# A change to a kernel

A Trainium2 kernel in raw Bass. Each change is traced through the code before it is run; then its result is given, and at the end why.

## The inputs

From the reference program:

~~~python
kernel_name = 'mk_vit_tower_d1_tok_img1024_r4_2f1231'
~~~

The reference program's inputs, by name, type and shape:

~~~text
x: float32 [16, 3, 96, 96]
L0_tok_W: float32 [256, 768]
L0_tok_b: float32 [256]
L0_tok_cls_token: float32 [1, 1, 256]
L0_tok_pos_embedding: float32 [1, 37, 256]
L0_attn_Wq: float32 [256, 1024]
L0_attn_Wk: float32 [256, 512]
L0_attn_Wv: float32 [256, 512]
L0_attn_Wo: float32 [1024, 256]
L0_ffn_shared_up: float32 [2, 128, 256]
L0_ffn_shared_down: float32 [2, 256, 128]
L0_ffn_routed_up: float32 [16, 128, 256]
L0_ffn_routed_down: float32 [16, 256, 128]
L0_ffn_router_w: float32 [16, 256]
~~~

## The kernel

This version passes the check below. Parts that the changes do not touch are left out, as marked.

~~~python
from contextlib import ExitStack
import concourse.bass as bass
from concourse import mybir
F32 = mybir.dt.float32
F32R = mybir.dt.float32r
BF16 = mybir.dt.bfloat16
ALU = mybir.AluOpType
ACT = mybir.ActivationFunctionType
AX_X = mybir.AxisListType.X
P = 128
IMAGES, PATCHES, TOKENS = 16, 36, 37
HALVES = 2
HT = IMAGES // HALVES * TOKENS
T = IMAGES * TOKENS
GROUPS = (3, 3, 2)
NG = HALVES * len(GROUPS)
GN = [g * TOKENS for g in GROUPS] * HALVES
G0 = [sum(GN[:g]) for g in range(NG)]
GMAX = max(GN)
TILES = -(-T // P)
TN = [min(P, T - i * P) for i in range(TILES)]
HID = 256
KH = HID // P
KP = 3 * 16 * 16 // P
# ... lines 25 to 30 stand in the diff
EXPW = KH * P + HID
SPLIT_RING = 4
WARM_UPS = 6
# ... lines 34 to 36 left out
MASKED = -1.0e30
EPS = 1e-5
QKV = (NH + 2 * NKV) * D
CHUNK = 512
# ... lines 41 to 45 left out
SCALE = float(D) ** -0.5
def build(nc, xT, wpT, aux_w, aux_sel, w_qkv, w_o, w_ffn, w_r, cos_t, sin_t, ident_in, mask_in, out):
    outer = ExitStack()
    with outer:
        def sb(name, shape, dt=F32, scope=outer):
# ... lines 51 to 66 stand in the diff
        wo_lo = sb("wo_lo", [P, NH, HID], F32R)
        wr_sb = sb("wr_sb", [P, KH, NROUTED])
        h = sb("h", [P, TILES, HID])
        hn = sb("hn", [P, 2, HID])
        hnT = sb("hnT", [P, KH, T])
        hnT_hi = sb("hnT_hi", [P, KH, T], F32R)
        hnT_lo = sb("hnT_lo", [P, KH, T], F32R)
        v_sb = sb("v_sb", [P, NG, NKV * D])
        stats = sb("stats", [P, 2 * TILES, 6])
        mv = sb("mv", [P, 2 * TILES, 2])
        vare = sb("vare", [P, 2 * TILES])
        lnv = sb("lnv", [P, 2 * TILES])
# ... lines 79 to 85 stand in the diff
        rsum = sb("rsum", [P, TILES])
        rinv = sb("rinv", [P, TILES])
        rlog = sb("rlog", [P, TILES, NROUTED])
        rexp = sb("rexp", [P, TILES, NROUTED + PADS])
        rrest = sb("rrest", [P, TILES, NROUTED + PADS])
        rtop = sb("rtop", [P, TILES, 8])
        gate = sb("gate", [P, TILES, NROUTED])
# ... lines 93 to 98 stand in the diff
        heads_lo = sb("heads_lo", [P, NH, T], F32R, late)
        att = ExitStack()
        wqkv_sb = sb("wqkv_sb", [P, KH, QKV], F32, att)
# ... lines 102 to 108 stand in the diff
        probs = sb("probs", [GMAX, 2, NH, GMAX], F32, att)
        probsT = sb("probsT", [GMAX, 2, NH, GMAX], F32, att)
        att.close()
# ... lines 112 to 115 left out
        act = sb("act", [P, ACT_RING, SPAN], F32, ffn)
        act_hi = sb("act_hi", [P, ACT_RING, SPAN], F32R, ffn)
# ... lines 118 to 124 stand in the diff
        l_aux = sem("l_aux")
        l_const = sem("l_const")
        l_qkv = [sem(f"l_qkv{c}") for c in range(QKV // CHUNK)]
# ... lines 128 to 130 left out
        l_ffn = [sem(f"l_ffn{n}") for n in range(6)]
        s_out = sem("s_out")
# ... lines 133 to 139 stand in the diff
        wo_lo_made = sem("wo_lo_made")
        zeros_made = sem("zeros_made")
        tok_made = sem("tok_made")
        h_kept = sem("h_kept")
# ... lines 144 to 155 left out
        qk_made = sem("qk_made")
        qk_swapped = sem("qk_swapped")
        qk_cos = sem("qk_cos")
        qk_sin = sem("qk_sin")
        qk_roped = sem("qk_roped")
# ... lines 161 to 170 stand in the diff
        pT_kept = sem("pT_kept")
        pv_made = sem("pv_made")
        pv_hi_kept = sem("pv_hi_kept")
        pv_lo_kept = sem("pv_lo_kept")
# ... lines 175 to 195 left out
        y_made = sem("y_made")
        y_added = sem("y_added")
# ... lines 198 to 204 stand in the diff
            else:
                a = KP * P * i + k * TN[i]
            return slice(a, a + TN[i])
        def load_chunk(queue, what, k):
            if what == "wp":
                queue.dma_start(wp_sb[:, k, :], wpT[:, k, :]).then_inc(l_wp[k], 16)
            else:
# ... lines 212 to 226 stand in the diff
            return slice(G0[g], G0[g] + GN[g])
        def half(b):
            return slice(b * HT, (b + 1) * HT)
        def tiles_with(t):
            return -(-t // P)
        def groups_with(t):
            return sum(G0[g] < t for g in range(NG))
        def quad(buf, g, c):
            return buf[0:GN[g], g % 2, QUAD * c:QUAD * c + QUAD, 0:GN[g]]
        def quad_bank(n, g, rows=None):
            return bank[n][0:rows or GN[g], 0:QUAD * GN[g]].rearrange("p (h t) -> p h t", h=QUAD)
        def per_head(buf, g, c):
            return buf[0:GN[g], g, QUAD * c:QUAD * c + QUAD].unsqueeze(2).broadcast_to([GN[g], QUAD, GN[g]])
# ... lines 240 to 260 left out
        def _(sp):
            def load_projection(c):
                cs = slice(c * CHUNK, (c + 1) * CHUNK)
                sp.dma_start(wqkv_sb[:, :, cs], w_qkv[:, c, :, :]).then_inc(l_qkv[c], 16)
            for k in range(KP):
                load_chunk(sp, ("wp", "x")[k % 2], k)
            sp.dma_start(auxs_sb[:], aux_sel).then_inc(l_aux, 16)
            sp.dma_start(ident[:], ident_in).then_inc(l_const, 16)
            load_projection(QKV_ORDER[0])
            sp.dma_start(mask_f[:], mask_in).then_inc(l_const, 16)
            load_projection(QKV_ORDER[1])
            sp.dma_start(cos_sb[:], cos_t).then_inc(l_rope, 16)
            sp.dma_start(sin_sb[:], sin_t).then_inc(l_rope, 16)
            for c in QKV_ORDER[2:]:
# ... lines 275 to 281 stand in the diff
            for n, (a, z) in enumerate(OUT_STORES):
                sp.wait_ge(y_added, ND - NP + n + 1)
                rows = TN[z - 1]
                sp.dma_start(out[a * P:(z - 1) * P + rows, :].rearrange("(i p) c -> p i c", p=rows),
                             h[0:rows, a:z, :]).then_inc(s_out, 16)
            sp.wait_ge(s_out, 16 * len(OUT_STORES))
        @block.gpsimd
        def _(pool):
            def qkv_low(n):
                c = QKV_ORDER[n]
                cs = slice(c * CHUNK, (c + 1) * CHUNK)
                pool.wait_ge(qkv_hi_made, n + 1)
                nc.gpsimd.tensor_tensor(wqkv_lo[:, :, cs], wqkv_sb[:, :, cs], wqkv_hi[:, :, cs].bitcast(F32),
                                        ALU.subtract).then_inc(qkv_lo_made, 1)
            def sine(n):
# ... lines 297 to 304 stand in the diff
                nc.gpsimd.tensor_tensor(quad(probs, g, c), quad(probs, g, c), per_head(sinv, g, c),
                                        ALU.mult).then_inc(sc_norm, 1)
            def low_parts(e):
                pool.wait_ge(l_ffn[e // 3], 16)
                pool.wait_ge(exp_hi_made, e + 1)
                if e == 2:
                    pool.wait_ge(sc_made, 2 * NG)
                nc.gpsimd.tensor_tensor(exp_lo[:, e % SPLIT_RING, :], ffn_sb[:, e, :],
                                        exp_hi[:, e % SPLIT_RING, :].bitcast(F32),
# ... lines 314 to 343 stand in the diff
            for k in range(KP):
                load_chunk(act_e, ("x", "wp")[k % 2], k)
            act_e.dma_start(aux_sb[:], aux_w).then_inc(l_aux, 16)
            for i in range(EARLY, TILES):
                late_x = slice(KP * P * i, KP * (P * i + TN[i]))
                act_e.dma_start(x_sb[:, late_x], xT[:, late_x]).then_inc(l_later_x[i - EARLY], 16)
            def qkv_high(n):
                c = QKV_ORDER[n]
                cs = slice(c * CHUNK, (c + 1) * CHUNK)
                act_e.wait_ge(l_qkv[c], 16)
                nc.scalar.activation(wqkv_hi[:, :, cs], wqkv_sb[:, :, cs], ACT.Copy).then_inc(qkv_hi_made, 1)
            def keep_tokens(i):
                act_e.wait_ge(hn_made, i + 1)
                nc.scalar.activation(h[0:TN[i], i, :], token_bank(i)[0:TN[i], 0:HID], ACT.Copy).then_inc(h_kept, 1)
            def inv_std(n):
                r = slice(0, TN[n % TILES])
                act_e.wait_ge(vare_made, n + 1)
                nc.scalar.activation(lnv[r, n:n + 1], vare[r, n:n + 1], ACT.Ln, scale=-2.0).then_inc(ln_made, 1)
                act_e.wait_ge(ln_made, n + 1)
                nc.scalar.activation(y0[r, n:n + 1], lnv[r, n:n + 1], ACT.Exp, scale=-0.5).then_inc(y0_made, 1)
            def turned_high(n):
# ... lines 365 to 371 stand in the diff
            def keep_turned(n):
                i = n % TILES
                act_e.wait_ge(lo_made, n + 1)
                src = turned_bank(n)[:, 0:KH * TN[i]].rearrange("p (k t) -> p k t", k=KH)
                nc.scalar.activation(hnT[:, :, tile(i)], src, ACT.Copy).then_inc(hnT_kept, 1)
            def wo_high():
                act_e.wait_ge(l_wo, 16)
                nc.scalar.activation(wo_hi[:], wo_sb[:], ACT.Copy).then_inc(wo_hi_made, 1)
            def swap(n):
# ... lines 381 to 400 stand in the diff
                                     ACT.Copy).then_inc(pv_hi_kept, 1)
            def high_parts(e):
                act_e.wait_ge(l_ffn[e // 3], 16)
                if e >= SPLIT_RING:
                    act_e.wait_ge(y_made, drain(e - SPLIT_RING, NP - 1) + 1)
                nc.scalar.activation(exp_hi[:, e % SPLIT_RING, :], ffn_sb[:, e, :], ACT.Copy).then_inc(exp_hi_made, 1)
            def gelu(u):
                e, b = UNITS[u]
                r, n = u % ACT_RING, SPANS[b][1] - SPANS[b][0]
                act_e.wait_ge(up_made, u + 1)
                if u >= ACT_RING:
                    act_e.wait_ge(act_lo_made, u - ACT_RING + 1)
                nc.scalar.activation(act[:, r, 0:n], bank[up_bank(u)][:, 0:n], ACT.Gelu).then_inc(act_made, 1)
                if u >= ACT_RING:
                    act_e.wait_ge(y_made, drained_by(u - ACT_RING))
                nc.scalar.activation(act_hi[:, r, 0:n], bank[up_bank(u)][:, 0:n], ACT.Gelu).then_inc(act_hi_made, 1)
            def router_exp():
                act_e.wait_ge(r_less, 1)
                nc.scalar.activation(rexp[:, :, 0:NROUTED], rlog[:], ACT.Exp).then_inc(r_exp, 1)
# ... lines 420 to 426 left out
            inv_std(2)
# ... lines 428 to 430 left out
            turned_high(2)
            keep_tokens(1)
# ... lines 433 to 517 stand in the diff
            gelu(0)
            turned_high(9)
# ... lines 520 to 524 left out
            high_parts(4)
# ... lines 526 to 554 left out
        def _(dve):
# ... lines 556 to 571 left out
            def norm_apply(n):
# ... lines 573 to 576 left out
                nc.vector.tensor_scalar(vyy[r, one], y0[r, one], y0[r, one], vare[r, one],
                                        ALU.mult, ALU.mult).then_inc(vyy_made, 1)
                dve.wait_ge(vyy_made, n + 1)
                nc.vector.tensor_scalar(rstd[r, one], vyy[r, one], 1.5, y0[r, one],
                                        ALU.add, ALU.mult).then_inc(rstd_made, 1)
# ... lines 582 to 584 left out
                nc.vector.tensor_scalar(hn[r, n % 2, :], normed(n), mv[r, n, 0:1], rstd[r, one],
                                        ALU.subtract, ALU.mult).then_inc(hn_made, 1)
            def turned_low(n):
                i = n % TILES
                dve.wait_ge(hi_made, n + 1)
                src = turned_bank(n)[:, 0:KH * TN[i]].rearrange("p (k t) -> p k t", k=KH)
# ... lines 591 to 608 stand in the diff
                    if n > first:
                        rope_add(n - 1)
                rope_add(last - 1)
# ... lines 612 to 630 stand in the diff
                dve.wait_ge(pv_hi_kept, 2 * g + c + 1)
                hs = slice(QUAD * c, QUAD * c + QUAD)
                nc.vector.tensor_tensor(heads_lo[:, hs, group(g)], quad_bank(c, g, P),
                                        heads_hi[:, hs, group(g)].bitcast(F32), ALU.subtract).then_inc(pv_lo_kept, 1)
            def add_residual(i):
                dve.wait_ge(wo_made, i + 1)
                r = slice(0, TN[i])
                nc.vector.tensor_tensor(h[r, i, :], turned_bank(TILES + i)[r, 0:HID], h[r, i, :],
                                        ALU.add).then_inc(h_added, 1)
            per_expert = [P, TILES, NROUTED]
            def router_less_max():
                logits = bank[7][0:P, 0:TILES * NROUTED].rearrange("p (i r) -> p i r", i=TILES)
                dve.wait_ge(rl_made, TILES)
                nc.vector.tensor_reduce(rmax[:], logits, AX_X, ALU.max).then_inc(r_max, 1)
# ... lines 645 to 674 left out
            def add_expert(e, p):
# ... lines 676 to 683 left out
                for k, i in enumerate(PIECES[p]):
                    r = slice(0, TN[i])
                    y = y_bank(d)[r, k * HID:(k + 1) * HID]
                    if e < NSHARED:
                        last = nc.vector.tensor_tensor(h[r, i, :], y, h[r, i, :], ALU.add)
                    else:
                        one = slice(e - NSHARED, e - NSHARED + 1)
                        last = nc.vector.scalar_tensor_tensor(h[r, i, :], y, gate[r, i, one], h[r, i, :],
                                                              ALU.mult, ALU.add)
                last.then_inc(y_added, 1)
            def make_zeros():
                nc.vector.memset(zeros[:], 0.0).then_inc(zeros_made, 1)
            def split_added():
                dve.wait_ge(l_aux, 32)
                nc.vector.tensor_copy(aux_high[64:128, :], aux_sb[64:128, :]).then_inc(c_aux_high, 1)
                nc.vector.tensor_copy(aux_pick[:].rearrange("p (i t) -> p i t", t=TOKENS),
                                      auxs_sb[:].unsqueeze(1).broadcast_to([P, IMAGES, TOKENS])).then_inc(c_pick, 1)
                nc.vector.tensor_copy(aux_parts[0:64, :], aux_sb[0:64, :]).then_inc(c_aux, 1)
# ... lines 702 to 713 stand in the diff
            def zero_logits():
                dve.wait_ge(pT_kept, 2 * NG)
                nc.vector.memset(bank[7][0:P, 0:TILES * NROUTED], 0.0).then_inc(rl_zeroed, 1)
# ... lines 717 to 724 left out
            turned_low(0)
            norm_stats(3)
            norm_stats(4)
            turned_low(1)
            turned_low(2)
# ... lines 730 to 831 stand in the diff
            norm_apply(8)
            add_residual(4)
            norm_stats(9)
            norm_apply(9)
            turned_low(8)
            turned_low(9)
# ... lines 838 to 914 left out
        def _(pe):
            def three(ps, pairs, more=False):
                for n, (a_hi, a_lo, b_hi, b_lo) in enumerate(pairs):
                    for m, (a, b) in enumerate(((a_hi, b_hi), (a_hi, b_lo), (a_lo, b_hi))):
                        last = nc.tensor.matmul(ps, a, b, start=(n == 0 and m == 0),
                                                stop=(n == len(pairs) - 1 and m == 2 and not more))
                return last
# ... lines 922 to 944 left out
            def turn_norm(n):
                i = n % TILES
                if n == 0:
                    pe.wait_ge(l_const, 32)
                pe.wait_ge(hn_made, n + 1)
                if 2 <= n < TILES:
                    pe.wait_ge(lo_made, n - 1)
                for k in range(KH):
                    last = nc.tensor.transpose(turned_bank(n)[:, k * TN[i]:(k + 1) * TN[i]],
# ... lines 954 to 973 stand in the diff
                    pe.wait_ge(qkv_lo_made, 4)
                if g >= 2:
                    pe.wait_ge(v_kept, g - 1)
                else:
                    pe.wait_ge(h_kept, TILES)
                vs = slice(ROPED * D, QKV)
                three(bank[g % 2][0:GN[g], :],
# ... lines 981 to 1008 stand in the diff
            def attend(g, c):
# ... lines 1010 to 1017 stand in the diff
                        bank[c][:, 2 * j * GN[g]:2 * (j + 1) * GN[g]].rearrange("p (h t) -> p h t", h=2),
                        v_sb[0:GN[g], g, kv * D:(kv + 1) * D],
                        probsT[0:GN[g], g % 2, 2 * kv:2 * kv + 2, 0:GN[g]], start=True, stop=True)
                last.then_inc(pv_made, 1)
            def project_out(i):
# ... lines 1023 to 1029 stand in the diff
                      [(heads_hi[:, k, tile(i)], heads_lo[:, k, tile(i)], wo_hi[:, k, :], wo_lo[:, k, :])
                       for k in range(NH)]).then_inc(wo_made, 1)
            def route(i):
# ... lines 1033 to 1036 left out
                for k in range(KH):
                    last = nc.tensor.matmul(bank[7][0:TN[i], i * NROUTED:(i + 1) * NROUTED], hnT[:, k, tile(i)],
                                            wr_sb[:, k, :], start=(k == 0), stop=(k == KH - 1))
                last.then_inc(rl_made, 1)
# ... lines 1041 to 1054 left out
            def down(e, p):
# ... lines 1056 to 1066 left out
                for k, i in enumerate(PIECES[p]):
                    a = slice(i * P - SPANS[b][0], i * P - SPANS[b][0] + TN[i])
                    last = three(y_bank(d)[0:TN[i], k * HID:(k + 1) * HID],
                                 [(act_hi[:, act_slot(x, b), a], act_lo[:, act_slot(x, b), a],
                                   exp_hi[:, x % SPLIT_RING, KH * P:], exp_lo[:, x % SPLIT_RING, KH * P:]) for x in both])
                last.then_inc(y_made, 1)
# ... lines 1073 to 1078 left out
            turn_norm(0)
            tokens_added(3)
            tokens(4)
# ... lines 1082 to 1157 stand in the diff
            turn_norm(8)
            for n in range(0, 4):
                up(n)
            turn_norm(9)
# ... lines 1162 to 1292 left out
~~~

## The check

Each version is built for the chip and then run in the instruction-level simulator with its race detector on. The run must end, and the outputs must be finite and agree with the reference within bounds. A version can fail by a data race, a semaphore race, a deadlock, NaN or inf, wrong values, a read of memory that it has not written, or a refusal by the build. The simulator fills memory that was never written with NaN and refuses most reads of bytes that still belong to an earlier tile.

## Change 1, to the kernel above

~~~diff
--- before.py
+++ after.py
@@ -25,6 +25,7 @@
 D = 128
 NH, NKV = 8, 4
 ROPED = NH + NKV
+PAIRS = ROPED // 2
 QUAD = 4
 NSHARED, NROUTED, TOPK = 2, 16, 4
 NEXP = NSHARED + NROUTED
@@ -51,16 +52,9 @@
             return scope.enter_context(nc.sbuf_tensor(name, shape, dt))
         def sem(name):
             return outer.enter_context(nc.semaphore(name))
-        aux_sb = sb("aux_sb", [P, HID])
-        aux_parts = sb("aux_parts", [P, HID], F32R)
-        aux_high = sb("aux_high", [P, HID], F32R)
-        auxs_sb = sb("auxs_sb", [P, TOKENS])
-        aux_pick = sb("aux_pick", [P, T], F32R)
         ident = sb("ident", [P, P])
         zeros = sb("zeros", [P, CHUNK], BF16)
-        ident_b = sb("ident_b", [P, P], BF16)
         mask_f = sb("mask_f", [GMAX, GMAX])
-        mask_b = sb("mask_b", [GMAX, QUAD, GMAX], BF16)
         cos_sb = sb("cos_sb", [P, HT])
         sin_sb = sb("sin_sb", [P, HT])
         wo_hi = sb("wo_hi", [P, NH, HID], F32R)
@@ -79,7 +73,7 @@
         y0 = sb("y0", [P, 2 * TILES])
         vyy = sb("vyy", [P, 2 * TILES])
         rstd = sb("rstd", [P, 2 * TILES])
-        smax = sb("smax", [GMAX, NG, NH])
+        slow = sb("slow", [GMAX, NG, NH])
         ssum = sb("ssum", [GMAX, NG, NH])
         sinv = sb("sinv", [GMAX, NG, NH])
         rmax = sb("rmax", [P, TILES])
@@ -93,6 +87,11 @@
         early = ExitStack()
         x_sb = sb("x_sb", [P, KP * T], F32, early)
         wp_sb = sb("wp_sb", [P, KP, HID], F32, early)
+        aux_sb = sb("aux_sb", [P, HID], F32, early)
+        aux_parts = sb("aux_parts", [P, HID], F32R, early)
+        aux_high = sb("aux_high", [P, HID], F32R, early)
+        auxs_sb = sb("auxs_sb", [P, TOKENS], F32, early)
+        aux_pick = sb("aux_pick", [P, T], F32R, early)
         early.close()
         late = ExitStack()
         heads_hi = sb("heads_hi", [P, NH, T], F32R, late)
@@ -102,7 +101,7 @@
         wqkv_hi = sb("wqkv_hi", [P, KH, QKV], F32R, att)
         wqkv_lo = sb("wqkv_lo", [P, KH, QKV], F32R, att)
         qk = sb("qk", [P, ROPED, T], F32, att)
-        swapped = sb("swapped", [P, 3, HT], F32, att)
+        swapped = sb("swapped", [P, 3, 2, HT], F32, att)
         unsplit = ExitStack()
         wo_sb = sb("wo_sb", [P, NH, HID], F32, unsplit)
         unsplit.close()
@@ -118,7 +117,9 @@
         act_lo = sb("act_lo", [P, ACT_RING, SPAN], F32R, ffn)
         ffn.close()
         late.close()
-        bank = [outer.enter_context(nc.psum_tensor(f"bank{n}", [P, CHUNK], F32)) for n in range(8)]
+        bank = [outer.enter_context(nc.psum_tensor(f"bank{n}", [P, CHUNK], F32)) for n in range(4)]
+        bank_pair = [outer.enter_context(nc.psum_tensor(f"bank{n}_{n + 1}", [P, 2, CHUNK], F32)) for n in (4, 6)]
+        bank += [pair[:, j, :] for pair in bank_pair for j in range(2)]
         l_x = [sem(f"l_x{k}") for k in range(KP)]
         l_later_x = [sem(f"l_later_x{i}") for i in range(EARLY, TILES)]
         l_wp = [sem(f"l_wp{k}") for k in range(KP)]
@@ -133,7 +134,6 @@
         c_pick = sem("c_pick")
         c_aux_high = sem("c_aux_high")
         c_aux = sem("c_aux")
-        c_made = sem("c_made")
         qkv_hi_made = sem("qkv_hi_made")
         qkv_lo_made = sem("qkv_lo_made")
         wo_hi_made = sem("wo_hi_made")
@@ -161,10 +161,8 @@
         v_made = sem("v_made")
         v_kept = sem("v_kept")
         sc_made = sem("sc_made")
-        sc_max = sem("sc_max")
         sc_less = sem("sc_less")
         sc_exp = sem("sc_exp")
-        sc_sum = sem("sc_sum")
         sc_inv = sem("sc_inv")
         sc_norm = sem("sc_norm")
         pT_turned = sem("pT_turned")
@@ -198,7 +196,7 @@
         EXPERT_LOADS = [(a, a + 3) for a in range(0, NEXP, 3)]
         OUT_STORES = [(0, 2), (2, 4), (4, TILES)]
         QKV_ORDER = (0, 2, 1, 3)
-        ROPE_ORDER = [0, 8, 1, 2, 9, 3, 4, 10, 5, 6, 11, 7]
+        ROPE_ORDER = [(0, 8), (1, 2), (3, 9), (4, 10), (5, 6), (7, 11)]
         def patches(i, k):
             if i < EARLY:
                 a = (k * EARLY + i) * P
@@ -212,15 +210,16 @@
                 early = slice(k * EARLY * P, (k + 1) * EARLY * P)
                 queue.dma_start(x_sb[:, early], xT[:, early]).then_inc(l_x[k], 16)
         def token_bank(i):
-            return bank[(0, 1, 6, 7, 0)[i]]
+            return bank[(0, 1, 6, 5, 0)[i]]
         def rope_unit(n):
-            return n // ROPED, ROPE_ORDER[n % ROPED]
-        def rope_bank(n):
-            return 4 + n % 4 if n < ROPED else 4 + n % 2
-        def rope_before(n):
-            if n < ROPED:
-                return n - 4 if n >= 4 else None
-            return max(m for m in range(n) if rope_bank(m) == rope_bank(n))
+            return n // PAIRS, ROPE_ORDER[n % PAIRS]
+        def rope_banks(n):
+            return bank_pair[(n + 1) % 2]
+        def pair_of(buf, n):
+            b, (first, second) = rope_unit(n)
+            return buf[:, first:second + 1:second - first, half(b)]
+        def turned_probs(g, c):
+            return c if g < 2 else 6 + c
         def tile(i):
             return slice(i * P, i * P + TN[i])
         def group(g):
@@ -275,7 +274,7 @@
                 load_projection(c)
             sp.dma_start(wo_sb[:], w_o).then_inc(l_wo, 16)
             sp.dma_start(wr_sb[:], w_r).then_inc(l_wr, 16)
-            sp.wait_ge(qk_made, HALVES * ROPED)
+            sp.wait_ge(qk_made, HALVES * PAIRS)
             sp.wait_ge(v_made, NG)
             for n, (a, z) in enumerate(EXPERT_LOADS):
                 sp.dma_start(ffn_sb[:, a:z, :], w_ffn[:, a:z, :]).then_inc(l_ffn[n], 16)
@@ -297,8 +296,8 @@
                 if n == 0:
                     pool.wait_ge(l_rope, 32)
                 pool.wait_ge(qk_swapped, n + 1)
-                nc.gpsimd.tensor_tensor(swapped[:, n % 3, :], swapped[:, n % 3, :], sin_sb[:],
-                                        ALU.mult).then_inc(qk_sin, 1)
+                nc.gpsimd.tensor_tensor(swapped[:, n % 3], swapped[:, n % 3],
+                                        sin_sb[:].unsqueeze(1).broadcast_to([P, 2, HT]), ALU.mult).then_inc(qk_sin, 1)
             def normalise(g, c):
                 pool.wait_ge(sc_exp, 2 * g + c + 1)
                 pool.wait_ge(sc_inv, 2 * g + c + 1)
@@ -314,30 +313,21 @@
                                         ALU.subtract).then_inc(exp_lo_made, 1)
             for n in range(0, 4):
                 qkv_low(n)
-            for n in range(0, 15):
+            for n in range(0, 12):
                 sine(n)
             normalise(0, 0)
-            sine(15)
             normalise(0, 1)
-            for n in range(16, 20):
-                sine(n)
             normalise(1, 0)
             normalise(1, 1)
-            sine(20)
             normalise(2, 0)
-            for n in range(21, 24):
-                sine(n)
             normalise(2, 1)
             normalise(3, 0)
             normalise(3, 1)
-            for n in range(0, 3):
-                low_parts(n)
             normalise(4, 0)
             normalise(4, 1)
-            low_parts(3)
             normalise(5, 0)
             normalise(5, 1)
-            for n in range(4, 18):
+            for n in range(0, 18):
                 low_parts(n)
         @block.scalar
         def _(act_e):
@@ -365,7 +355,7 @@
                 i = n % TILES
                 act_e.wait_ge(hnT_turned, n + 1)
                 if n >= TILES:
-                    act_e.wait_ge(qk_made, HALVES * ROPED)
+                    act_e.wait_ge(qk_made, HALVES * PAIRS)
                     act_e.wait_ge(v_made, NG)
                 src = turned_bank(n)[:, 0:KH * TN[i]].rearrange("p (k t) -> p k t", k=KH)
                 nc.scalar.activation(hnT_hi[:, :, tile(i)], src, ACT.Copy).then_inc(hi_made, 1)
@@ -381,20 +371,25 @@
                 act_e.wait_ge(qk_made, n + 1)
                 if n >= 3:
                     act_e.wait_ge(qk_roped, n - 2)
-                ps = bank[rope_bank(n)]
-                nc.scalar.activation(swapped[0:64, n % 3, :], ps[64:128, 0:HT], ACT.Copy)
-                nc.scalar.activation(swapped[64:128, n % 3, :], ps[0:64, 0:HT], ACT.Copy).then_inc(qk_swapped, 1)
+                ps = rope_banks(n)
+                nc.scalar.activation(swapped[0:64, n % 3], ps[64:128, :, 0:HT], ACT.Copy)
+                nc.scalar.activation(swapped[64:128, n % 3], ps[0:64, :, 0:HT], ACT.Copy).then_inc(qk_swapped, 1)
             def keep_v(g):
                 act_e.wait_ge(v_made, g + 1)
                 nc.scalar.activation(v_sb[0:GN[g], g, :], bank[g % 2][0:GN[g], :], ACT.Copy).then_inc(v_kept, 1)
             def exps(g, c):
                 act_e.wait_ge(sc_less, 2 * g + c + 1)
-                nc.scalar.activation(quad(probs, g, c), quad(probs, g, c), ACT.Exp, scale=SCALE).then_inc(sc_exp, 1)
+                for j in range(QUAD):
+                    hd = QUAD * c + j
+                    scores_of = probs[0:GN[g], g % 2, hd, 0:GN[g]]
+                    last = nc.scalar.activation(scores_of, scores_of, ACT.Exp, bias=slow[0:GN[g], g, hd:hd + 1], scale=-1.0,
+                                                accum_out=ssum[0:GN[g], g, hd:hd + 1])
+                last.then_inc(sc_exp, 1)
             def keep_pT(g, c):
                 act_e.wait_ge(pT_turned, 2 * g + c + 1)
                 if g >= 2:
                     act_e.wait_ge(pv_made, 2 * (g - 2) + c + 1)
-                nc.scalar.activation(quad(probsT, g, c), quad_bank(6 + c, g), ACT.Copy).then_inc(pT_kept, 1)
+                nc.scalar.activation(quad(probsT, g, c), quad_bank(turned_probs(g, c), g), ACT.Copy).then_inc(pT_kept, 1)
             def heads_high(g, c):
                 act_e.wait_ge(pv_made, 2 * g + c + 1)
                 nc.scalar.activation(heads_hi[:, QUAD * c:QUAD * c + QUAD, group(g)], quad_bank(c, g, P),
@@ -433,85 +428,74 @@
             keep_tokens(2)
             inv_std(3)
             inv_std(4)
-            swap(0)
             keep_tokens(3)
             keep_tokens(4)
-            for n in range(1, 4):
-                swap(n)
+            swap(0)
+            swap(1)
             turned_high(3)
             turned_high(4)
-            swap(4)
-            swap(5)
+            swap(2)
             keep_v(0)
-            for n in range(6, 9):
-                swap(n)
+            swap(3)
             wo_high()
             keep_v(1)
             keep_v(2)
-            for n in range(9, 12):
+            swap(4)
+            swap(5)
+            keep_v(3)
+            keep_v(4)
+            swap(6)
+            swap(7)
+            keep_v(5)
+            for n in range(8, 12):
                 swap(n)
-            keep_v(3)
             exps(0, 0)
-            keep_v(4)
-            for n in range(12, 15):
-                swap(n)
             exps(0, 1)
-            swap(15)
-            swap(16)
-            keep_v(5)
-            swap(17)
-            swap(18)
-            exps(1, 0)
-            swap(19)
             keep_pT(0, 0)
             keep_pT(0, 1)
+            exps(1, 0)
             exps(1, 1)
-            exps(2, 0)
-            swap(20)
-            swap(21)
-            exps(2, 1)
             heads_high(0, 0)
             heads_high(0, 1)
             keep_pT(1, 0)
-            swap(22)
-            swap(23)
             keep_pT(1, 1)
+            exps(2, 0)
+            exps(2, 1)
             heads_high(1, 0)
             heads_high(1, 1)
-            high_parts(0)
+            keep_pT(2, 0)
+            keep_pT(2, 1)
             exps(3, 0)
-            keep_pT(2, 0)
             exps(3, 1)
+            heads_high(2, 0)
+            heads_high(2, 1)
+            keep_pT(3, 0)
+            keep_pT(3, 1)
             exps(4, 0)
-            for n in range(1, 4):
-                high_parts(n)
-            heads_high(2, 0)
-            keep_pT(2, 1)
-            keep_pT(3, 0)
             exps(4, 1)
-            heads_high(2, 1)
-            inv_std(5)
-            keep_pT(3, 1)
-            exps(5, 0)
             heads_high(3, 0)
             heads_high(3, 1)
+            keep_pT(4, 0)
+            keep_pT(4, 1)
+            exps(5, 0)
             exps(5, 1)
+            heads_high(4, 0)
+            heads_high(4, 1)
+            keep_pT(5, 0)
+            keep_pT(5, 1)
+            heads_high(5, 0)
+            heads_high(5, 1)
+            for n in range(0, 4):
+                high_parts(n)
+            inv_std(5)
             turned_high(5)
             keep_turned(5)
             inv_std(6)
-            keep_pT(4, 0)
-            keep_pT(4, 1)
             inv_std(7)
-            heads_high(4, 0)
-            heads_high(4, 1)
-            keep_pT(5, 0)
             turned_high(6)
-            keep_pT(5, 1)
             turned_high(7)
             keep_turned(6)
             keep_turned(7)
-            heads_high(5, 0)
-            heads_high(5, 1)
             inv_std(8)
             turned_high(8)
             inv_std(9)
@@ -591,18 +575,15 @@
                 nc.vector.tensor_tensor(hnT_lo[:, :, tile(i)], src, hnT_hi[:, :, tile(i)].bitcast(F32),
                                         ALU.subtract).then_inc(lo_made, 1)
             def cosine(n):
-                b, head = rope_unit(n)
                 if n == 0:
                     dve.wait_ge(l_rope, 32)
                 dve.wait_ge(qk_swapped, n + 1)
-                nc.vector.tensor_tensor(qk[:, head, half(b)], bank[rope_bank(n)][:, 0:HT], cos_sb[:],
-                                        ALU.mult).then_inc(qk_cos, 1)
+                nc.vector.tensor_tensor(pair_of(qk, n), rope_banks(n)[:, :, 0:HT],
+                                        cos_sb[:].unsqueeze(1).broadcast_to([P, 2, HT]), ALU.mult).then_inc(qk_cos, 1)
             def rope_add(n):
-                b, head = rope_unit(n)
                 dve.wait_ge(qk_cos, n + 1)
                 dve.wait_ge(qk_sin, n + 1)
-                nc.vector.tensor_tensor(qk[:, head, half(b)], qk[:, head, half(b)], swapped[:, n % 3, :],
-                                        ALU.add).then_inc(qk_roped, 1)
+                nc.vector.tensor_tensor(pair_of(qk, n), pair_of(qk, n), swapped[:, n % 3], ALU.add).then_inc(qk_roped, 1)
             def rope(first, last):
                 for n in range(first, last):
                     cosine(n)
@@ -612,19 +593,19 @@
             def less_max(g, c):
                 if g == 0 and c == 0:
                     dve.wait_ge(wo_lo_made, 1)
+                if g == 0 and c == 0:
+                    dve.wait_ge(l_const, 32)
                 dve.wait_ge(sc_made, 2 * g + c + 1)
-                nc.vector.tensor_reduce(smax[0:GN[g], g, QUAD * c:QUAD * c + QUAD], quad_bank(2 + c, g),
-                                        AX_X, ALU.max).then_inc(sc_max, 1)
-                dve.wait_ge(sc_max, 2 * g + c + 1)
                 if g >= 2:
                     dve.wait_ge(pT_turned, 2 * (g - 2) + c + 1)
-                nc.vector.tensor_tensor(quad(probs, g, c), quad_bank(2 + c, g), per_head(smax, g, c),
-                                        ALU.subtract).then_inc(sc_less, 1)
+                for j in range(QUAD):
+                    hd = QUAD * c + j
+                    last = nc.vector.tensor_tensor_reduce(
+                        probs[0:GN[g], g % 2, hd, 0:GN[g]], bank[2 + c][0:GN[g], j * GN[g]:(j + 1) * GN[g]],
+                        mask_f[0:GN[g], 0:GN[g]], -SCALE, -MASKED, ALU.add, ALU.min, slow[0:GN[g], g, hd:hd + 1])
+                last.then_inc(sc_less, 1)
             def inv_sum(g, c):
                 dve.wait_ge(sc_exp, 2 * g + c + 1)
-                nc.vector.tensor_reduce(ssum[0:GN[g], g, QUAD * c:QUAD * c + QUAD], quad(probs, g, c),
-                                        AX_X, ALU.add).then_inc(sc_sum, 1)
-                dve.wait_ge(sc_sum, 2 * g + c + 1)
                 nc.vector.reciprocal(sinv[0:GN[g], g, QUAD * c:QUAD * c + QUAD],
                                      ssum[0:GN[g], g, QUAD * c:QUAD * c + QUAD]).then_inc(sc_inv, 1)
             def heads_low(g, c):
@@ -702,12 +683,6 @@
                 dve.wait_ge(c_aux_high, 1)
                 nc.vector.tensor_tensor(aux_parts[64:128, :], aux_sb[64:128, :], aux_high[64:128, :].bitcast(F32),
                                         ALU.subtract).then_inc(c_aux, 1)
-            def constants(n):
-                if n == 0:
-                    dve.wait_ge(l_const, 32)
-                    nc.vector.tensor_copy(ident_b[:], ident[:]).then_inc(c_made, 1)
-                else:
-                    nc.vector.tensor_copy(mask_b[:], mask_f[:].unsqueeze(1).broadcast_to([GMAX, QUAD, GMAX])).then_inc(c_made, 1)
             def wo_low():
                 dve.wait_ge(wo_hi_made, 1)
                 nc.vector.tensor_tensor(wo_lo[:], wo_sb[:], wo_hi[:].bitcast(F32), ALU.subtract).then_inc(wo_lo_made, 1)
@@ -730,102 +705,80 @@
             norm_apply(3)
             norm_apply(4)
             cosine(0)
-            constants(0)
+            cosine(1)
+            turned_low(3)
             rope_add(0)
-            for n in range(1, 4):
-                cosine(n)
-            turned_low(3)
             rope_add(1)
-            constants(1)
+            cosine(2)
+            turned_low(4)
             rope_add(2)
+            cosine(3)
             rope_add(3)
+            wo_low()
             cosine(4)
             cosine(5)
-            turned_low(4)
             rope_add(4)
             rope_add(5)
-            for n in range(6, 9):
-                cosine(n)
-            for n in range(6, 9):
-                rope_add(n)
-            wo_low()
+            cosine(6)
+            rope_add(6)
+            cosine(7)
+            rope_add(7)
+            cosine(8)
+            rope_add(8)
             cosine(9)
+            rope_add(9)
+            cosine(10)
+            rope_add(10)
+            cosine(11)
+            rope_add(11)
             less_max(0, 0)
-            cosine(10)
-            cosine(11)
-            for n in range(9, 12):
-                rope_add(n)
+            less_max(0, 1)
             inv_sum(0, 0)
-            cosine(12)
-            less_max(0, 1)
-            rope_add(12)
-            cosine(13)
-            cosine(14)
+            inv_sum(0, 1)
             less_max(1, 0)
-            rope_add(13)
-            rope_add(14)
-            inv_sum(0, 1)
-            cosine(15)
-            cosine(16)
             less_max(1, 1)
-            rope_add(15)
-            rope_add(16)
-            cosine(17)
+            inv_sum(1, 0)
+            inv_sum(1, 1)
+            heads_low(0, 0)
+            heads_low(0, 1)
             less_max(2, 0)
-            cosine(18)
-            rope_add(17)
-            rope_add(18)
-            cosine(19)
-            inv_sum(1, 0)
-            rope_add(19)
-            inv_sum(1, 1)
             less_max(2, 1)
             inv_sum(2, 0)
-            cosine(20)
-            cosine(21)
-            less_max(3, 0)
-            rope_add(20)
-            rope_add(21)
-            heads_low(0, 0)
-            heads_low(0, 1)
-            cosine(22)
-            cosine(23)
-            rope_add(22)
-            rope_add(23)
+            inv_sum(2, 1)
             heads_low(1, 0)
             heads_low(1, 1)
+            less_max(3, 0)
             less_max(3, 1)
-            less_max(4, 0)
-            inv_sum(2, 1)
             inv_sum(3, 0)
             inv_sum(3, 1)
+            heads_low(2, 0)
+            heads_low(2, 1)
+            less_max(4, 0)
+            less_max(4, 1)
+            inv_sum(4, 0)
+            inv_sum(4, 1)
+            heads_low(3, 0)
+            heads_low(3, 1)
+            less_max(5, 0)
+            less_max(5, 1)
+            inv_sum(5, 0)
+            inv_sum(5, 1)
+            heads_low(4, 0)
+            heads_low(4, 1)
+            heads_low(5, 0)
+            heads_low(5, 1)
             add_residual(0)
             norm_stats(5)
-            less_max(4, 1)
-            heads_low(2, 0)
-            less_max(5, 0)
-            heads_low(2, 1)
             norm_apply(5)
-            less_max(5, 1)
-            heads_low(3, 0)
-            heads_low(3, 1)
             turned_low(5)
-            inv_sum(4, 0)
-            inv_sum(4, 1)
-            inv_sum(5, 0)
-            inv_sum(5, 1)
             add_residual(1)
             norm_stats(6)
             add_residual(2)
             norm_stats(7)
             norm_apply(6)
             norm_apply(7)
-            heads_low(4, 0)
-            heads_low(4, 1)
             turned_low(6)
             turned_low(7)
-            heads_low(5, 0)
-            heads_low(5, 1)
             zero_logits()
             add_residual(3)
             norm_stats(8)
@@ -954,20 +907,21 @@
                                                hn[0:TN[i], n % 2, k * P:(k + 1) * P], ident[0:TN[i], 0:TN[i]])
                 last.then_inc(hnT_turned, 1)
             def project(n):
-                b, head = rope_unit(n)
-                if n % ROPED == 0:
+                b, heads = rope_unit(n)
+                if n % PAIRS == 0:
                     pe.wait_ge(lo_made, tiles_with((b + 1) * HT))
-                if n < ROPED:
-                    pe.wait_ge(qkv_lo_made, QKV_ORDER.index(head * D // CHUNK) + 1)
-                before = rope_before(n)
-                if before is not None:
-                    pe.wait_ge(qk_cos, before + 1)
-                elif n >= 2:
-                    pe.wait_ge(h_kept, n + 1)
-                cs = slice(head * D, (head + 1) * D)
-                three(bank[rope_bank(n)][:, 0:HT],
-                      [(wqkv_hi[:, k, cs], wqkv_lo[:, k, cs], hnT_hi[:, k, half(b)], hnT_lo[:, k, half(b)])
-                       for k in range(KH)]).then_inc(qk_made, 1)
+                if n >= 2:
+                    pe.wait_ge(qk_cos, n - 1)
+                else:
+                    pe.wait_ge(h_kept, 3 + n)
+                for j, head in enumerate(heads):
+                    if n < PAIRS:
+                        pe.wait_ge(qkv_lo_made, QKV_ORDER.index(head * D // CHUNK) + 1)
+                    cs = slice(head * D, (head + 1) * D)
+                    last = three(rope_banks(n)[:, j, 0:HT],
+                                 [(wqkv_hi[:, k, cs], wqkv_lo[:, k, cs], hnT_hi[:, k, half(b)], hnT_lo[:, k, half(b)])
+                                  for k in range(KH)])
+                last.then_inc(qk_made, 1)
             def values(g):
                 pe.wait_ge(lo_made, tiles_with(G0[g] + GN[g]))
                 if g == 0:
@@ -981,28 +935,29 @@
                       [(hnT_hi[:, k, group(g)], hnT_lo[:, k, group(g)], wqkv_hi[:, k, vs], wqkv_lo[:, k, vs])
                        for k in range(KH)]).then_inc(v_made, 1)
             def scores(g, c):
-                pe.wait_ge(qk_roped, ROPED * (g // len(GROUPS)) + (c + 1) * ROPED // 2)
+                pe.wait_ge(qk_roped, PAIRS * (g // len(GROUPS)) + (c + 1) * PAIRS // 2)
                 if g == 0:
-                    pe.wait_ge(c_made, 2)
                     pe.wait_ge(lo_made, TILES)
                 if g:
                     pe.wait_ge(sc_less, 2 * (g - 1) + c + 1)
-                nc.tensor.matmul(quad_bank(2 + c, g), ident_b[0:GN[g], 0:GN[g]],
-                                 mask_b[0:GN[g], :, 0:GN[g]], start=True, stop=False, skip_group_check=True)
                 for j in range(QUAD):
                     hd = QUAD * c + j
                     last = nc.tensor.matmul(bank[2 + c][0:GN[g], j * GN[g]:(j + 1) * GN[g]],
                                             qk[:, hd, group(g)], qk[:, NH + hd * NKV // NH, group(g)],
-                                            start=False, stop=(j == QUAD - 1), skip_group_check=True)
+                                            start=True, stop=True)
                 last.then_inc(sc_made, 1)
             def turn_probs(g, c):
                 pe.wait_ge(sc_norm, 2 * g + c + 1)
-                if g:
+                if g == 0:
+                    pe.wait_ge(v_kept, NG)
+                elif g == 1:
+                    pe.wait_ge(pv_lo_kept, c + 1)
+                elif g == 2:
+                    pe.wait_ge(qk_cos, HALVES * PAIRS)
+                else:
                     pe.wait_ge(pT_kept, 2 * (g - 1) + c + 1)
-                else:
-                    pe.wait_ge(qk_cos, ROPED)
                 for j in range(QUAD):
-                    last = nc.tensor.transpose(bank[6 + c][0:GN[g], j * GN[g]:(j + 1) * GN[g]],
+                    last = nc.tensor.transpose(bank[turned_probs(g, c)][0:GN[g], j * GN[g]:(j + 1) * GN[g]],
                                                probs[0:GN[g], g % 2, QUAD * c + j, 0:GN[g]],
                                                ident[0:GN[g], 0:GN[g]])
                 last.then_inc(pT_turned, 1)
@@ -1010,8 +965,6 @@
                 pe.wait_ge(pT_kept, 2 * g + c + 1)
                 if g:
                     pe.wait_ge(pv_lo_kept, 2 * (g - 1) + c + 1)
-                else:
-                    pe.wait_ge(v_kept, NG)
                 for j in range(2):
                     kv = 2 * c + j
                     last = nc.tensor.matmul(
@@ -1023,7 +976,7 @@
                 pe.wait_ge(pv_lo_kept, 2 * groups_with(i * P + TN[i]))
                 if i == 0:
                     pe.wait_ge(wo_lo_made, 1)
-                    pe.wait_ge(qk_cos, HALVES * ROPED)
+                    pe.wait_ge(qk_cos, HALVES * PAIRS)
                 if i >= 2:
                     pe.wait_ge(hnT_kept, i - 1)
                 three(turned_bank(TILES + i)[0:TN[i], 0:HID],
@@ -1082,76 +1035,66 @@
             tokens_added(4)
             turn_norm(1)
             turn_norm(2)
-            for n in range(0, 3):
-                project(n)
+            project(0)
             turn_norm(3)
             turn_norm(4)
-            for n in range(3, 7):
-                project(n)
+            project(1)
+            project(2)
             values(0)
-            project(7)
-            project(8)
+            project(3)
             values(1)
             values(2)
-            for n in range(9, 12):
+            project(4)
+            project(5)
+            values(3)
+            values(4)
+            project(6)
+            project(7)
+            values(5)
+            for n in range(8, 12):
                 project(n)
             scores(0, 0)
-            values(3)
-            values(4)
-            project(12)
-            project(13)
             scores(0, 1)
-            project(14)
             scores(1, 0)
             scores(1, 1)
-            project(15)
-            project(16)
-            values(5)
-            project(17)
-            project(18)
-            scores(2, 0)
             turn_probs(0, 0)
-            project(19)
             turn_probs(0, 1)
-            scores(2, 1)
-            project(20)
-            scores(3, 0)
-            project(21)
             attend(0, 0)
             attend(0, 1)
+            scores(2, 0)
+            scores(2, 1)
             turn_probs(1, 0)
-            project(22)
-            project(23)
             turn_probs(1, 1)
-            turn_probs(2, 0)
             attend(1, 0)
             attend(1, 1)
+            scores(3, 0)
             scores(3, 1)
+            turn_probs(2, 0)
+            turn_probs(2, 1)
+            attend(2, 0)
+            attend(2, 1)
             scores(4, 0)
-            project_out(0)
             scores(4, 1)
-            attend(2, 0)
-            turn_probs(2, 1)
             turn_probs(3, 0)
-            scores(5, 0)
-            attend(2, 1)
             turn_probs(3, 1)
             attend(3, 0)
+            attend(3, 1)
+            scores(5, 0)
             scores(5, 1)
-            attend(3, 1)
-            turn_norm(5)
-            project_out(1)
-            project_out(2)
             turn_probs(4, 0)
             turn_probs(4, 1)
             attend(4, 0)
             attend(4, 1)
             turn_probs(5, 0)
             turn_probs(5, 1)
+            attend(5, 0)
+            attend(5, 1)
+            project_out(0)
+            turn_norm(5)
+            project_out(1)
+            project_out(2)
             turn_norm(6)
             turn_norm(7)
-            attend(5, 0)
-            attend(5, 1)
             project_out(3)
             project_out(4)
             route(0)
~~~

### Trace

1. Hunks in order.
- `PAIRS` = 6. The five `aux_*` tensors move into scope `early`; `ident_b` and `mask_b` go.
- `smax` becomes `slow`. `swapped` becomes [P,3,2,HT].
- PSUM becomes banks 0-3 plus two pairs (4,5) and (6,7). `c_made`, `sc_max` and `sc_sum` go.
- `ROPE_ORDER` holds pairs. `token_bank(3)` moves from bank 7 to bank 5. `rope_banks`, `pair_of` and `turned_probs` are new.
- SP and `turned_high` wait for 12 on `qk_made`. Pool runs 12 sines, then the normalises, then 18 `low_parts`.
- ACT: `swap` per pair, `exps` per head with bias and `accum_out`, `keep_pT` on `turned_probs`, new order.
- DVE: paired cosine/add, `tensor_tensor_reduce`, a shorter `inv_sum`, `constants` gone, new order.
- PE: paired `project`, `scores` without the mask matmul, new waits in `turn_probs`, `attend` without `v_kept`, new order.

2. Can the aux tensors be overwritten early? `early` holds x 14208 B and wp 6144 B, total 20352. Aux adds 3072 + 148 + 2368, ending at about 25950. `heads_hi` and `heads_lo` take 2·18944 = 37888 from the same base, so aux lies under `heads_lo`; `wqkv_sb` begins past it. `heads_low` writes only after `pv_hi_kept`, hence after `pv_made` on PE, whose matmuls complete in program order after `tokens_added(4)`. The DVE readers of aux are earlier and feed PE. No DMA lands there.

3. Space: `swapped` grows 3552 B. Leaving the outer scope are 5588 + 256 + 888 B, and the early region still fits under `late`. Usage falls.

4. `swapped` shifts `wo_sb` and `probs` alike. `probs` (7104 B) and part of `probsT` overlie `wo_sb` (8192 B). `less_max(0, 0)` still waits `wo_lo_made`, which follows `wo_hi_made`. The FFN region overlies the wqkv tensors, `qk` and perhaps `swapped`. SP waits 12 on `qk_made` and 6 on `v_made`; `low_parts(2)` keeps its `sc_made` 12. `gelu(0)` follows `up(0)`, issued on PE after every score and every `turn_probs`. The exact FFN layout is left out, but those chains cover every att reader.

5. Pair addressing: (0,8) gives 0:9:8, so 0 and 8; (1,2) gives 1:3:1; (3,9) gives 3:10:6; (4,10) gives 4:11:6; (5,6); (7,11) gives 7:12:4. All 12 heads occur once. `scores(g,0)` waits for 3 pairs, which hold heads 0-3 and 8, 9; its keys are 8, 8, 9, 9. `scores(g,1)` waits for 6. For g=3 the counts are 9 and 12. Correct.

6. Rope banks: n=0 uses 6,7; n=1 uses 4,5. Bank 6 held token tile 2, and project(0) waits `h_kept` 3. Bank 5 holds tile 3, and project(1) waits 4. `keep_tokens` waits `hn_made`, so DVE's norm reads are over as well. For n=2 the wait is `qk_cos` 1, for n=11 it is 10: each is cosine(n-2), itself after the swap. Each head has its own bank, so its `start` clears nothing of the other head's.

7. The swap ring has 3 slots: swap(3) waits `qk_roped` 1, swap(11) waits 9, so the add on that slot is done. Sine and add keep their waits. The operands are [64,2,296] and [P,2,296], one PSUM input, and GpSimd touches SBUF only.

8. Does turning probs in banks 0,1 collide with values or attend? `turn_probs(0,c)` waits `v_kept` 6. `attend(0,c)` waits `pT_kept` c+1, so ACT has read bank c. `turn_probs(1,c)` waits `pv_lo_kept` c+1, so both readers of the attend result are done. `attend(1,c)` waits `pT_kept` 3+c. `turn_probs(2,c)` goes to banks 6,7 after `qk_cos` 12; `turn_probs(3,c)` waits `pT_kept` 5+c. `attend(2,c)` waits `pv_lo_kept` 3+c. PE has passed `v_kept` before any attend. Every reuse is ordered.

9. Scores: four matmuls with `start=True` on disjoint columns of one bank. The Trainium skill's PSUM page says `first_mm` clears bits, not data, over the bank; nothing accumulates, so each result stays.

10. Softmax arithmetic, with scale applied after op0: the output is -SCALE·(s+mask), and `slow` is the minimum from start 1e30, which is -SCALE·max. `exps` computes exp(SCALE·s - SCALE·max); a masked entry gives about -8.8e28, so exp is 0. `accum_out` gives the row sum, at least 1. The unmasked diagonal exists for GN 111 and 74. The skill does not give the argument order of `tensor_tensor_reduce`; scale, start, op0, op1, accumulator is the one that fits the values.

11. New reads: `mask_f` is read by DVE after `l_const` 32. `slow` is read after `sc_less`, on the fourth DVE instruction of a FIFO queue; `ssum` after `sc_exp` likewise. PE reads `ident` after its own `l_const` wait in `turn_norm(0)`. `less_max(2,c)` waits `pT_turned` c+1 before reusing probs slot 0. `tensor_tensor_reduce` has one PSUM and one SBUF input, legal for VectorE.

12. Deadlock, first part. ACT `keep_tokens(4)` needs norm_apply(4), which of PE's `turn_norm` calls needs none later than turn_norm(2). PE turn_norm(3), (4) need `lo_made` 2, 3. DVE turned_low(3) needs turned_high(3), behind swap(1), behind project(1), which needs `h_kept` 4: satisfied. turned_low(4) follows cosine(2), whose project(2) needs `qk_cos` 1. `wo_low` needs `wo_high`, behind swap(3), which needs cosine(1) and roped 1. swap(5) needs roped 3; swap(6) needs roped 4; values(5) needs `v_kept` 4. All come earlier.

13. Deadlock, middle. PE issues scores(1,·) before turn_probs(0,0), which needs inv_sum(0,0) and exps(0,0). DVE inv_sum(1,0) needs exps(1,0), behind keep_pT(0,1), fed by turn_probs(0,1). turn_probs(1,0) needs heads_low(0,0), issued before less_max(2,0). scores(3,0) needs `sc_less` 5, less_max(2,0). exps(3,0) needs less_max(3,0), behind heads_low(1,1), fed by heads_high(1,1). attend(4,0) needs heads_low(3,0), after exps(4,1) on ACT. The pattern closes each trip.

14. Deadlock, tail. ACT heads_high(5,1) precedes high_parts(0..3), which need l_ffn[0] and [1]. project_out(0) needs `pv_lo_kept` 4. inv_std(7) needs project_out(2), which needs `hnT_kept` 1 from keep_turned(5), before it. project_out(3) needs keep_turned(6), after turn_norm(6), (7). `zero_logits` needs `pT_kept` 12. No cycle. Bank use by `up` is left out; the PE has by then waited `pv_lo_kept` 12 and `pT_kept` 12.

15. Removed names: printed uses of `c_made`, `sc_max`, `sc_sum`, `smax`, `rope_bank` and `mask_b` are all gone. `bank[4..7]` are now slices of a pair, still indexable as [P,512].

16. Weighing: no fault emerges. The riskiest new access is `turn_probs(1,c)` into bank c, closed by `pe.wait_ge(pv_lo_kept, c + 1)`. What remains is the reduce instruction's semantics and the unprinted lines. The forecast is a pass.

Verdict before the run: it passes the check (chance of passing: 84 in 100).

### Result

The version passed the check.

## Why change 1 passed

A near version deadlocked:

~~~text
DeadlockException: Deadlock detected!
simulate(): machine quiescent with 47 timeline(s) still parked — deadlock:
  core 0 I-133: parked on SemWait { wait: SyncWait { sync_type: semaphore, id: 153, ant_name: Some("qk_swapped"), wait_mode: sem_ge_imm, wait_value: Some(12), wait_reg: None }, receive_overhead_ns: 35 }
  core 0 I-1697: parked on SemWait { wait: SyncWait { sync_type: semaphore, id: 168, ant_name: Some("pv_lo_kept"), wait_mode: sem_ge_imm, wait_value: Some(1), wait_reg: None }, receive_overhead_ns: 29 }
~~~

From that version to this one (the hunks that bear on the fault; 3 others are left out):

~~~diff
--- before.py
+++ after.py
@@ -314,27 +314,19 @@
             for n in range(0, 4):
                 qkv_low(n)
-            for n in range(0, 7):
+            for n in range(0, 12):
                 sine(n)
             normalise(0, 0)
-            sine(7)
             normalise(0, 1)
-            sine(8)
-            sine(9)
             normalise(1, 0)
             normalise(1, 1)
             normalise(2, 0)
-            sine(10)
-            sine(11)
             normalise(2, 1)
             normalise(3, 0)
             normalise(3, 1)
-            for n in range(0, 3):
-                low_parts(n)
             normalise(4, 0)
             normalise(4, 1)
-            low_parts(3)
             normalise(5, 0)
             normalise(5, 1)
-            for n in range(4, 18):
+            for n in range(0, 18):
                 low_parts(n)
         @block.scalar
@@ -728,55 +717,59 @@
             wo_low()
             cosine(4)
-            less_max(0, 0)
             cosine(5)
             rope_add(4)
             rope_add(5)
-            inv_sum(0, 0)
-            less_max(0, 1)
             cosine(6)
-            less_max(1, 0)
             rope_add(6)
-            inv_sum(0, 1)
             cosine(7)
-            less_max(1, 1)
             rope_add(7)
             cosine(8)
-            less_max(2, 0)
             rope_add(8)
             cosine(9)
+            rope_add(9)
+            cosine(10)
+            rope_add(10)
+            cosine(11)
+            rope_add(11)
+            less_max(0, 0)
+            less_max(0, 1)
+            inv_sum(0, 0)
+            inv_sum(0, 1)
+            less_max(1, 0)
+            less_max(1, 1)
             inv_sum(1, 0)
-            rope_add(9)
             inv_sum(1, 1)
+            heads_low(0, 0)
+            heads_low(0, 1)
+            less_max(2, 0)
             less_max(2, 1)
             inv_sum(2, 0)
-            cosine(10)
-            less_max(3, 0)
-            rope_add(10)
-            heads_low(0, 0)
-            heads_low(0, 1)
-            cosine(11)
-            rope_add(11)
+            inv_sum(2, 1)
             heads_low(1, 0)
             heads_low(1, 1)
+            less_max(3, 0)
             less_max(3, 1)
-            less_max(4, 0)
-            inv_sum(2, 1)
             inv_sum(3, 0)
             inv_sum(3, 1)
+            heads_low(2, 0)
+            heads_low(2, 1)
+            less_max(4, 0)
+            less_max(4, 1)
+            inv_sum(4, 0)
+            inv_sum(4, 1)
+            heads_low(3, 0)
+            heads_low(3, 1)
+            less_max(5, 0)
+            less_max(5, 1)
+            inv_sum(5, 0)
+            inv_sum(5, 1)
+            heads_low(4, 0)
+            heads_low(4, 1)
+            heads_low(5, 0)
+            heads_low(5, 1)
             add_residual(0)
             norm_stats(5)
-            less_max(4, 1)
-            heads_low(2, 0)
-            less_max(5, 0)
-            heads_low(2, 1)
             norm_apply(5)
-            less_max(5, 1)
-            heads_low(3, 0)
-            heads_low(3, 1)
             turned_low(5)
-            inv_sum(4, 0)
-            inv_sum(4, 1)
-            inv_sum(5, 0)
-            inv_sum(5, 1)
             add_residual(1)
             norm_stats(6)
@@ -1058,45 +1047,39 @@
             project(4)
             project(5)
-            scores(0, 0)
             values(3)
             values(4)
             project(6)
+            project(7)
+            values(5)
+            for n in range(8, 12):
+                project(n)
+            scores(0, 0)
             scores(0, 1)
             scores(1, 0)
             scores(1, 1)
-            project(7)
-            values(5)
-            project(8)
-            scores(2, 0)
             turn_probs(0, 0)
-            project(9)
             turn_probs(0, 1)
-            scores(2, 1)
-            scores(3, 0)
-            project(10)
             attend(0, 0)
             attend(0, 1)
+            scores(2, 0)
+            scores(2, 1)
             turn_probs(1, 0)
-            project(11)
             turn_probs(1, 1)
-            turn_probs(2, 0)
             attend(1, 0)
             attend(1, 1)
+            scores(3, 0)
             scores(3, 1)
+            turn_probs(2, 0)
+            turn_probs(2, 1)
+            attend(2, 0)
+            attend(2, 1)
             scores(4, 0)
-            project_out(0)
             scores(4, 1)
-            attend(2, 0)
-            turn_probs(2, 1)
             turn_probs(3, 0)
-            scores(5, 0)
-            attend(2, 1)
             turn_probs(3, 1)
             attend(3, 0)
+            attend(3, 1)
+            scores(5, 0)
             scores(5, 1)
-            attend(3, 1)
-            turn_norm(5)
-            project_out(1)
-            project_out(2)
             turn_probs(4, 0)
             turn_probs(4, 1)
~~~

The easiest place to break was the order on DVE once `turn_probs(1, c)` writes banks 0 and 1. Its new wait, `pe.wait_ge(pv_lo_kept, c + 1)`, needs `heads_low(0, c)`. `less_max(3, c)` waits `pT_turned` 3+c, which is `turn_probs(1, c)` itself. So `heads_low(0, 0)` has to precede `less_max(3, 0)` in DVE's queue.

The near version issued `less_max(3, 0)`, `rope_add(10)`, then `heads_low(0, 0)`. PE stops at `turn_probs(1, 0)` on `pv_lo_kept` 1, as the message prints. DVE stops, by the code, at `less_max(3, 0)` on `pT_turned` 3; that wait is not among the printed ones. `project(11)` sits behind the stopped PE instruction, so `qk_swapped` never reaches 12. The other printed wait is likely Pool's `sine(11)`, a consequence.

In this version `heads_low(0, 0)` and `heads_low(0, 1)` stand before `less_max(2, 0)`, and every `project` and `sine` is issued before the first `turn_probs` and `normalise`, so the cycle has no start. The kernel before the change also put `less_max(3, 0)` ahead of `heads_low(0, 0)`; there `turn_probs(1, c)` wrote bank 6+c and waited for `sc_norm` and `pT_kept`, not for `pv_lo_kept`. The rule, a queue stops at its first unmet wait, is shown by the code and the message.

On a chip. No chip run of this version is shown, and a pass in the simulator leaves that open.

The trace in hindsight. The forecast was right. Step 13 decided it: "turn_probs(1,0) needs heads_low(0,0), issued before less_max(2,0)", together with step 8's bank handover. Neither names the return edge, `less_max(3, c)` waiting for `pT_turned` 3+c; step 11 gives only the g=2 case. Step 10 guessed the argument order of `tensor_tensor_reduce`, and the pass settles it for the simulator. Step 12's claim on `norm_apply(4)`, step 4's FFN layout and step 14's banks for `up` rest on left-out lines; the pass found no fault there. Whether the banks of `turned_bank` meet the new use of bank 5 was not examined, and its lines are left out.

To carry over. When a PSUM result moves to a bank with another reader and gains a wait on that reader, follow the new wait to its engine and check that no instruction queued ahead of the awaited one waits for the moved write.
